# A change to a kernel

A Trainium2 kernel in raw Bass. Each change is traced through the code before it is run; then its result is given, and at the end why.

## The inputs

The reference program's inputs, by name, type and shape:

~~~text
x: float32 [100000, 64]
src: int32 [25000]
dst: int32 [25000]
edge_attr_3: float32 [25000, 3]
edge_weight: float32 [25000]
L0_gnn_w_proj: float32 [4, 64, 64]
L0_gnn_radial_score: float32 [4, 64]
L0_gnn_tangential_score: float32 [4, 64]
L0_gnn_radial_distance_scale: float32 []
L0_gnn_w_out: float32 [64, 64]
L1_gnn_nb_W: float32 [3, 64, 64]
L1_gnn_nb_b: float32 [3, 64]
L1_gnn_self_W: float32 [3, 64, 64]
L1_gnn_self_b: float32 [3, 64]
L1_gnn_att1_W: float32 [3, 128, 64]
L1_gnn_att1_b: float32 [3, 64]
L1_gnn_att2_W: float32 [3, 64, 1]
L1_gnn_att2_b: float32 [3, 1]
~~~

## The kernel

This version passes the check below. Parts that the changes do not touch are left out, as marked.

~~~python
from contextlib import ExitStack
import numpy as np
import concourse.bass as bass
from concourse import mybir
F32 = mybir.dt.float32
BF16 = mybir.dt.bfloat16
I32 = mybir.dt.int32
ALU = mybir.AluOpType
ACT = mybir.ActivationFunctionType
AX = mybir.AxisListType
ds = bass.ds
P = 128
N, F = 100000, 64
E = 25000
HEADS, LAYERS = 4, 3
H8 = 2 * HEADS
GAMMA, ZETA = -0.45, 1.05
LN_EPS = 1e-5
TE = 126
CARRY = TE
T = 200
HT = T // 2
SLOTS = T * TE
C = 4
NCH = T // C
RING = 5
DEEP = 24
ROWF = 2 * F + 1
GRP = 5
NG = T // GRP
EP_ = 125
PAIRS_IN = 2 * 16 * T // RING
ROWS_IN = PAIRS_IN + 16 * T // RING
SORT = 32768
SW = SORT // P
HALF = N // 2
OFFSET = 1 << 23
FLIP = -2147483648 + 32767
NOWHERE = 2.0e6
FAR = 1.0e6
T1 = 196
SL1 = T1 * P
RB1 = SL1 // 256
NC1 = T1 // C
USE_DST, USE_PUT, USE_POS = 0, 1, 2
LOW = -1.0e38
HUGE = 3.4028234663852886e38
HC = 8
KC = T // HC
SCAN = KC * TE
RW = 8
DCH = 96
DB = NCH
DA = DCH - DB
TAILP = (N - P * RW * DCH) // (2 * RW)
assert P * RW * DCH + 2 * RW * TAILP == N
def build(nc, a, out):
    ctx = ExitStack()
    with ctx:
        def sb(name, shape, dt=F32):
            return ctx.enter_context(nc.sbuf_tensor(name, shape, dt))
        def sem(name):
            return ctx.enter_context(nc.semaphore(name))
        def dram(name, shape, dt=F32):
            return nc.dram_tensor(name, shape, dt, kind="Internal").ap()
        def at(ap, offset, pattern):
            return bass.AP(tensor=ap.tensor, offset=offset, ap=pattern)
        key_d = dram("keys", (2, SORT))
        e_d = dram("edge_rows", (E, ROWF))
        dstf_d = dram("dst_float", (E, 1))
        NTROW = 128 + T * 128 + 128
        node_d = dram("tile_nodes", (2, NTROW))
        flag_d = dram("tile_flags", (2, 2, T))
# ... lines 74 to 84 left out
        S = regs[:, :].bitcast(BF16).rearrange("p (t e) -> p t e", e=P)
# ... lines 86 to 91 left out
        KA, KB = b1[:, 0:512], b1[:, 512:1024]
        NI = b1[:, 1024:1536].bitcast(I32)
        NF = b1[:, 1536:2048]
        EI = b1[:, 2048:2560].bitcast(I32)
        T1t, T2t = b1[:, 2560:3072], b1[:, 3072:3584]
        SG = b1[:, 4352:4368]
        PI = b1[:, 4368:4369].bitcast(I32)
        PB = b1[:, 4369:4376].bitcast(I32)
        TR = b1[0:HT, 4400:4400 + 512].bitcast(I32)
# ... lines 101 to 105 left out
        ND = ndf[:, 0:254].rearrange("r (q j) -> r q j", j=127)
# ... lines 107 to 109 left out
        NE = b1[0:HT, 9080:9080 + 252].rearrange("r (q j) -> r q j", j=126)
        NLt = b1[0:HT, 9600:9602]
        FUt = b1[0:HT, 9602:9604]
        NX = ndf[0:RB1, 254:512]
        NXr = b2[0:RB1, 2000:2258]
        EX, EXr = b2[0:RB1, 2300:2556], b2[0:RB1, 2600:2856]
        NP, EP = b2[0:RB1, 2900:3158], b2[0:RB1, 3200:3456]
        SC, SN = b2[0:RB1, 3500:3756], b2[0:RB1, 3800:4056]
        FULL = b2[0:RB1, 4060:4061]
        N48 = b2[0:RB1, 4061:4062]
        SMB = b2[0:RB1, 4100:4228].bitcast(BF16)
        PIX = [b2[0:RB1, 4300 + k * RB1:4300 + (k + 1) * RB1] for k in range(2)]
        PADT = b1[0:1, 9700:9828]
        INIT = b1[0:100, 10000:11000]
        node = [sb("node0", [P, T])]
        scat_i = [sb(f"scat_i{o}", [P, n_], I32) for o, n_ in enumerate((T, T1))]
        own_i = sb("own_i", [P, T1], I32)
        far_i = sb("far_i", [P, T1], I32)
# ... lines 128 to 131 left out
        G = sb("G", [P, 2, C, 2, F])
        XC = sb("XC", [P, 2, C, 2, F])
        SQ = sb("SQ", [P, 2, C, 2, F])
        VS = sb("VS", [P, 2, C, F])
        TS = sb("TS", [P, 2, C, F])
# ... lines 137 to 141 left out
        GR = regs[:, 0:DEEP * 8 * F].rearrange("p (r c d f) -> p r c d f", c=C, d=2, f=F)
        ROW = b2[:, 6000:6000 + 2 * C * ROWF].rearrange("p (b c f) -> p b c f", b=2, f=ROWF)
        DT = [regs[0:F + 1, k * GRP * P:(k + 1) * GRP * P] for k in range(2)]
        SE = sb("SE", [P, T, 2])
        Zs = [t_[:, :, :, :, :].rearrange("p b c d f -> p (b c d f)").rearrange("p (c h f) -> p c h f", c=C, f=F) for t_ in (G, XC)]
        ZTs = [SQ[:, :, :, :, :].rearrange("p b c d f -> p (b c d f)"), den[:, 1024:2048]]
        LGP = regs[:, 9480:9480 + T * H8]
        BT = den[:, 3200:4000].rearrange("p (t h) -> p t h", h=HEADS)
        NB = [den[:, k * 512:(k + 1) * 512].rearrange("p (t e) -> p t e", e=P) for k in range(2)]
        STg = [den[:, 2048 + k * 512:2560 + k * 512].rearrange("p (t e) -> p t e", e=P) for k in range(2)]
        IDS = den[0:64, 0:SCAN + 2]
        SQn = den[0:64, 0:SCAN]
        SAME = regs[0:64, 0:SCAN + 1]
        NEG = regs[0:64, 3160:3160 + SCAN + 1]
        SL = regs[0:64, 6320:6320 + SCAN]
        SP_ = regs[0:64, 9480:9480 + SCAN]
# ... lines 158 to 160 left out
        FLS = den[0:F, 4000:4400].rearrange("f (t k) -> f t k", k=2)
        AF, AB, BF_, BB = [den[0:F, k * 200:(k + 1) * 200] for k in range(4)]
        CF = den[0:F, 1024:1424].rearrange("f (k t) -> f k t", k=2)
        CT = den[0:HT, 1424:1680].rearrange("r (q f) -> r q f", f=F)
        FLB = [sb(f"FLB{o}", [F, 2, T]) for o in range(1)]
# ... lines 166 to 170 left out
        TAB = regs[:, 9500:9884].bitcast(BF16).rearrange("p (k j) -> p k j", k=3)
        four = lambda ap: ap.rearrange("p c d f -> p (c d) f")
        LR = [[regs[:, 6400 + b * 768 + n_ * 256:6656 + b * 768 + n_ * 256].rearrange("p (k f) -> p k f", f=F) for n_ in range(3)] for b in range(2)]
# ... lines 174 to 177 left out
        QI = [regs[:, 11880 + k * T1:11880 + (k + 1) * T1].bitcast(I32) for k in range(3)]
        far_r = regs[:, 12468:12468 + T1]
        ER = regs[0:RB1, 12670:12798].bitcast(BF16).rearrange("r (q j) -> r q j", q=2)
        FT = [den[:, b * 256:(b + 1) * 256] for b in range(2)]
        F12 = [den[:, 512 + b * 512:1024 + b * 512] for b in range(2)]
        HH = [den[:, 1536 + b * 256:1792 + b * 256] for b in range(2)]
        RB = [XC[:, b, 0:2].rearrange("p c d f -> p (c d f)").bitcast(BF16) for b in range(2)]
        OH = [SQ[:, b, 0:2].rearrange("p c d f -> p (c d f)").bitcast(BF16) for b in range(2)]
        PICK = [den[:, 1024 + k * 256:1280 + k * 256] for k in range(C)]
        Z = [den[:, 2048 + b * 256:2304 + b * 256].rearrange("p (k f) -> p k f", f=F) for b in range(2)]
        MR, PF, PB_, MT, DEGR = [den[0:RB1, 2560 + k * 256:2816 + k * 256] for k in range(5)]
        B1, B2, CARF, CARB = [den[0:1, 3840 + k * 100:3840 + k * 100 + RB1] for k in range(4)]
        X2 = den[0:1, 4240:4242]
        SUM = [G[:, b, 0:2].rearrange("p c d f -> p (c d) f") for b in range(2)]
# ... lines 192 to 198 left out
        farf = sb("farf", [P, T1])
        steps = sb("steps", [P, 256])
        row_of = sb("row_of", [P, 1])
        perm_i = [perm0, VAL1[:, :].bitcast(I32)]
        posv = VAL0[:, :]
        smr = sb("smr", [RB1, 257])
        SWAP = sb("SWAP", [P, P])
# ... lines 206 to 218 left out
        bank = [ctx.enter_context(nc.psum_tensor(f"bank{i}", [P, 512], F32)) for i in range(8)]
        s = {}
        def signal(name):
            if name not in s:
                s[name] = sem(name)
            return s[name]
# ... lines 225 to 239 left out
        def staged(n, stages):
            for i in range(n + max(lag for lag, _ in stages)):
                for lag, fn in stages:
                    if 0 <= i - lag < n:
                        fn(i - lag)
        def flat8(t_, b):
            return t_[:, b].rearrange("p c d f -> p (c d f)")
        def pair_major(t_):
            return t_[:, 0:T1].rearrange("p (c h q) -> p q h c", q=2, h=2)
        def by_pair(t_):
            return t_.rearrange("p (q h) f -> p q h f", h=2)
        def by_half(t_):
            return t_.rearrange("p (h q) f -> p q h f", h=2)
        def early(c):
            return isinstance(c, int) and c < 2
        def tiles(c, shift=0):
            return slice(c * C + shift, c * C + shift + C) if isinstance(c, int) else ds(c * C + shift, C)
        def one(c, k):
            return slice(c * C + k, c * C + k + 1) if isinstance(c, int) else ds(c * C + k, 1)
        def bc(ap, n):
            return ap.unsqueeze(len(ap.shape)).broadcast_to([*ap.shape, n])
        ctx.enter_context(nc.allow_non_contiguous_dma(reason="columns of flags, biases and ends of tiles"))
        block = ctx.enter_context(nc.Block())
        def dense_rows(ap, c):
            if isinstance(c, int):
                return ap[0:P * RW * DCH, :].rearrange("(p c r) f -> c p r f", c=DCH, r=RW)[c]
            return ap[0:P * RW * DCH, :].rearrange("(p c r) f -> c p r f", c=DCH, r=RW)[ds(c, 1)].rearrange("o p r f -> (o p) r f")
        def dense_tail(ap, u):
            return ap[P * RW * DCH:N, :].rearrange("(p u r) f -> u p r f", u=2, r=RW)[u]
        dBuf = list(zip(dX, dC, dQ))
        assert all(len(range(k, DA + 2, 3)) == (DA + 2) // 3 for k in range(3))
        RUN_A, RUN_B = ("da", 0, 0), ("da", DA + 2, (DA + 2) // 3)
        LOOP_A, LOOP_B = ("dl", 0, 0), ("dl", DB, DB // 2)
        def dense_stores(k):
            return len(range(k, DA + 2, 3))
        def dense_first(v, tag, c, k, n, j, buf):
            X_, C_, _ = buf[k]
            v.wait_ge(signal(f"{tag[0]}_in{k}"), (j + (tag[2] + 1)) * 16)
            v.tensor_reduce(dstat[0:n, k, 0], X_[0:n], AX.X, ALU.add)
            v.drain()
            v.scalar_tensor_tensor(C_[0:n], dstat[0:n, k, 0].unsqueeze(2).broadcast_to([n, RW, F]), -1.0 / F,
                                   X_[0:n], ALU.mult, ALU.add).then_inc(signal(f"{tag[0]}_cen"), 1)
        def dense_second(v, tag, c, k, n, buf):
            v.wait_ge(signal(f"{tag[0]}_sq"), c + (tag[1] + 1))
            v.tensor_reduce(dstat[0:n, k, 1], buf[k][2][0:n], AX.X, ALU.add).then_inc(signal(f"{tag[0]}_var"), 1)
        def dense_third(v, tag, c, k, n, buf):
            X_, C_, _ = buf[k]
            v.wait_ge(signal(f"{tag[0]}_std"), c + (tag[1] + 1))
            v.reciprocal(dstat[0:n, k, 2], dstat[0:n, k, 2])
            v.drain()
            v.scalar_tensor_tensor(C_[0:n], C_[0:n], 0.0,
                                   dstat[0:n, k, 2].unsqueeze(2).broadcast_to([n, RW, F]), ALU.max, ALU.mult)
            v.drain()
            v.tensor_tensor(X_[0:n], X_[0:n], C_[0:n], ALU.add).then_inc(signal(f"{tag[0]}_done"), 1)
        def dense_square(s_, tag, c, k, n, buf):
            s_.wait_ge(signal(f"{tag[0]}_cen"), c + (tag[1] + 1))
            s_.activation(buf[k][2][0:n], buf[k][1][0:n], ACT.Square).then_inc(signal(f"{tag[0]}_sq"), 1)
        def dense_root(s_, tag, c, k, n, buf):
            s_.wait_ge(signal(f"{tag[0]}_var"), c + (tag[1] + 1))
            s_.activation(dstat[0:n, k, 2], dstat[0:n, k, 1], ACT.Sqrt, bias=eps_c[0:n, :], scale=1.0 / F).then_inc(signal(f"{tag[0]}_std"), 1)
        def dense_sp(sp, tag, src, dst):
            t_ = tag
            def load(c, k, j):
                if j is not None:
                    sp.wait_ge(signal(f"{t_[0]}_out{k}"), (j + t_[2]) * 16)
                if isinstance(c, int) and c >= DA:
                    sp.dma_start(dX[k][0:TAILP], dense_tail(src, c - DA)).then_inc(signal(f"{t_[0]}_in{k}"), 16)
                else:
                    sp.dma_start(dX[k], dense_rows(src, c)).then_inc(signal(f"{t_[0]}_in{k}"), 16)
            def store(c, k):
                sp.wait_ge(signal(f"{t_[0]}_done"), c + (t_[1] + 1))
                if isinstance(c, int) and c >= DA:
                    sp.dma_start(dense_tail(dst, c - DA), dX[k][0:TAILP]).then_inc(signal(f"{t_[0]}_out{k}"), 16)
                else:
                    sp.dma_start(dense_rows(dst, c), dX[k]).then_inc(signal(f"{t_[0]}_out{k}"), 16)
            for c in range(3):
# ... lines 316 to 327 left out
        def dense_dve(v, tag):
            t_, parts = tag, lambda c: P if not isinstance(c, int) or c < DA else TAILP
            dense_first(v, t_, 0, 0, P, 0, dBuf)
            dense_first(v, t_, 1, 1, P, 0, dBuf)
# ... lines 332 to 345 left out
        def dense_act(s_, tag):
            t_, parts = tag, lambda c: P if not isinstance(c, int) or c < DA else TAILP
            dense_square(s_, t_, 0, 0, P, dBuf)
            turns = (DA - 1) // 3
            with s_.Fori(0, turns) as j:
                for k in range(3):
                    dense_square(s_, t_, j * 3 + k + 1, (k + 1) % 3, P, dBuf)
                    dense_root(s_, t_, j * 3 + k, k, P, dBuf)
            for c in range(3 * turns, DA + 2):
                if c + 1 < DA + 2:
                    dense_square(s_, t_, c + 1, (c + 1) % 3, parts(c + 1), dBuf)
                dense_root(s_, t_, c, c % 3, parts(c), dBuf)
        def pairs_sp(sp):
            for c in range(NCH + 1):
                if c < NCH:
                    b = c % 2
                    if c >= 2:
                        sp.wait_ge(signal(f"dl_out{b}"), 16 * (c // 2))
                    sp.dma_start(dBuf[b][0], dense_rows(a["x"], c + DA)).then_inc(signal(f"dl_in{b}"), 16)
                if c:
                    e, b = c - 1, (c - 1) % 2
                    sp.wait_ge(signal("g_row"), e + 1)
                    sp.dma_start(at(e_d, e * C * ROWF, [[T * ROWF, EP_], [1, C * ROWF]]),
                                 ROW[0:EP_, b].rearrange("p c f -> p (c f)")).then_inc(signal(f"e_out{b}"), 16)
                    sp.wait_ge(signal("dl_done"), e + 1)
                    sp.dma_start(dense_rows(x1_d, e + DA), dBuf[b][0]).then_inc(signal(f"dl_out{b}"), 16)
            for b in range(2):
                sp.wait_ge(signal(f"dl_out{b}"), 16 * (NCH // 2))
        def norm_dve(v, tag, c, b, dtag, buf, rows):
            flat = lambda t_: t_[:, b].rearrange("p c d f -> p (c d) f")
            v.tensor_reduce(stat[:, b, 0], rows, AX.X, ALU.add)
            v.drain()
            v.scalar_tensor_tensor(flat(XC), bc(stat[:, b, 0], F), -1.0 / F, rows, ALU.mult, ALU.add).then_inc(signal(f"{tag}_cen"), 1)
            if c:
                dense_third(v, dtag, c - 1, 1 - b, P, buf)
            v.wait_ge(signal(f"{tag}_sq"), c + 1)
            v.tensor_reduce(stat[:, b, 1], flat(SQ), AX.X, ALU.add).then_inc(signal(f"{tag}_var"), 1)
            dense_first(v, dtag, c, b, P, c // 2, buf)
            v.wait_ge(signal(f"{tag}_std"), c + 1)
            v.reciprocal(stat[:, b, 2], stat[:, b, 2])
            v.drain()
            v.scalar_tensor_tensor(flat(XC), flat(XC), 0.0, bc(stat[:, b, 2], F), ALU.max, ALU.mult)
            v.drain()
        def norm_act(s_, tag, c, b, dtag, buf):
            if c:
                dense_root(s_, dtag, c - 1, 1 - b, P, buf)
            s_.wait_ge(signal(f"{tag}_cen"), c + 1)
            s_.activation(SQ[:, b], XC[:, b], ACT.Square).then_inc(signal(f"{tag}_sq"), 1)
            s_.wait_ge(signal(f"{tag}_var"), c + 1)
            s_.activation(stat[:, b, 2], stat[:, b, 1], ACT.Sqrt, bias=eps_c[:, :], scale=1.0 / F).then_inc(signal(f"{tag}_std"), 1)
            dense_square(s_, dtag, c, b, P, buf)
        def pair_need(c):
            return (32 * C) * (c // RING + 1)
        def rows_need(q):
            return PAIRS_IN + (16 * GRP) * (q // RING + 1)
        def pairs(ap):
            return ap.rearrange("p c f -> p (c f)")
        def build_S_sp(sp, tag, o):
            def step(c, b, j):
                if not early(c):
                    sp.wait_ge(signal(f"{tag}_made{b}"), j)
                off = 128 + c * 512
                src = node_d[o:o + 1, off:off + 512] if isinstance(c, int) else node_d[o:o + 1, ds(off, 512)]
                sp.dma_start(NB[b].rearrange("p t e -> p (t e)"), src.broadcast_to([P, 512])).then_inc(signal(f"{tag}_ids{b}"), 16)
            pipelined(sp, [(0, step)])
        def build_S_dve(v, tag, o):
            def step(c, b, j):
                v.wait_ge(signal(f"{tag}_ids{b}"), (j + 1) * 16)
                v.tensor_tensor(S[:, tiles(c), :], NB[b], bc(node[o][:, tiles(c)], P), ALU.is_equal).then_inc(signal(f"{tag}_made{b}"), 1)
            pipelined(v, [(0, step)])
            v.drain()
            v.tensor_copy(SE[:, :, :], S[:, :, TE:])
            v.drain().then_inc(signal(f"{tag}_S"), 1)
        def carry_dve(v, tag, i=0):
            nl, fu = FLB[0][:, 0, :], FLB[0][:, 1, :]
            m = T - 1
            v.wait_ge(signal(f"{tag}_fl_c"), NCH * (i + 1))
            v.tensor_tensor(AF, nl, fu, ALU.mult)
            v.tensor_tensor(AB[:, 0:m], nl[:, 0:m], fu[:, 1:T], ALU.mult)
            v.tensor_tensor(BF_[:, 0:m], nl[:, 0:m], FLS[:, 0:m, 1], ALU.mult)
            v.tensor_tensor(BB[:, 0:m], nl[:, 0:m], FLS[:, 1:T, 0], ALU.mult)
            v.memset(CF[:, :, :], 0.0)
            v.drain()
            v.tensor_tensor_scan(CF[:, 0, 1:T], AF[:, 0:m], BF_[:, 0:m], 0.0, ALU.mult, ALU.add)
            v.tensor_tensor_scan(CF[:, 1, 0:m][:, ::-1], AB[:, 0:m][:, ::-1], BB[:, 0:m][:, ::-1], 0.0, ALU.mult, ALU.add)
            v.drain().then_inc(signal(f"{tag}_carry"), 1)
            v.wait_ge(signal(f"{tag}_carry_t"), i + 1)
            v.tensor_copy(CT.rearrange("r q f -> r (q f)"), bank[0][0:HT, 0:256]).then_inc(signal(f"{tag}_carry"), 1)
        def carry_pe(pe, tag, i=0):
            pe.wait_ge(signal(f"{tag}_carry"), 2 * i + 1)
            for q in range(4):
                ins = pe.transpose(bank[0][0:HT, q * F:(q + 1) * F], CF[:, q // 2, (q % 2) * HT:(q % 2 + 1) * HT], ident[0:F, 0:F])
            ins.then_inc(signal(f"{tag}_carry_t"), 1)
        def carry_sp(sp, tag, big, i=0):
            sp.wait_ge(signal(f"{tag}_carry"), 2 * i + 2)
            for q in range(4):
                sp.dma_start(big[CARRY + q // 2:CARRY + q // 2 + 1, (q % 2) * HT:(q % 2 + 1) * HT, :], CT[:, q, :]).then_inc(signal(f"{tag}_carried"), 16)
        def L0_sp(sp):
            for h in range(H8):
# ... lines 445 to 448 left out
                sp.dma_start(IDS[rows, SCAN + 1:SCAN + 2], at(node_d, 128 + KC * 128, [[KC * 128, HC], [1, 1]])).then_inc(signal("scan_ids"), 16)
            for n_ in range(2):
                sp.wait_ge(signal("ends_up"), n_ + 1)
                sp.dma_start(crow[0:1, 0:320], ccol[0:64, 0:5]).then_inc(signal("ends_row"), 16)
                sp.wait_ge(signal("carry_row"), n_ + 1)
                sp.dma_start(ccol[0:64, 5:7], carr[0:1, 0:128]).then_inc(signal("carry_col"), 16)
            sp.dma_start(FLB[0][:, :, :], at(flag_d, 0, [[0, F], [1, 2 * T]])).then_inc(signal("flags"), 16)
            sp.wait_ge(signal("alpha_out"), 4)
            build_S_sp(sp, "s0", 0)
            carry_sp(sp, "m", big1)
        def L0_pool(g, top):
            def step(c, b, j):
                g.wait_ge(signal("n_rows"), c + 1)
                g.sem_inc(signal("turn"), 1)
                for k in range(C):
                    g.indirect_dma_start(x1_d, bass.IndirectOffsetOnAxis(ap=idx_s[:, b, k:k + 1], axis=0), G[:, b, k, 0, :], None,
                                         bounds_check=top, oob_is_err=False).then_inc(signal(f"n_out{b}"), 16)
            pipelined(g, [(0, step)])
            for b in range(2):
                g.wait_ge(signal(f"n_out{b}"), 16 * C * (NCH // 2))
            g.sem_inc(signal("x1_fixed"), 1)
        def segment_ends(v, data, op0, op1, first, mask):
            v.tensor_tensor_scan(SP_, mask[:, 0:SCAN], data, first, op0, op1)
            v.tensor_tensor_scan(SQn[:, ::-1], mask[:, 1:SCAN + 1][:, ::-1], data[:, ::-1], first, op0, op1)
            v.drain()
            v.tensor_copy(ccol[0:64, 0:1], SP_[:, SCAN - 1:SCAN])
            v.tensor_copy(ccol[0:64, 1:2], SQn[:, 0:1]).then_inc(signal("ends_up"), 1)
        def row_carry(v, n_, is_max):
            R = crow[0:1, 0:320].rearrange("o (q k) -> o q k", k=5)
            last, frst, lp, ln_, full = [R[:, :, k] for k in range(5)]
            m = 63
            A_, B_ = carr[0:1, 128:192], carr[0:1, 192:256]
            A2_, B2_ = carr[0:1, 256:320], carr[0:1, 320:384]
            O = carr[0:1, 0:128].rearrange("o (q k) -> o q k", k=2)
            first = LOW if is_max else 0.0
            v.wait_ge(signal("ends_row"), 16 * (n_ + 1))
            v.memset(O, first)
            v.tensor_tensor(A_[:, 0:m], lp[:, 1:64], full[:, 0:m], ALU.mult)
            v.tensor_tensor(A2_[:, 0:m], ln_[:, 0:m], full[:, 1:64], ALU.mult)
            if is_max:
# ... lines 489 to 495 left out
                op0, op1 = ALU.add, ALU.max
            else:
                v.tensor_tensor(B_[:, 0:m], lp[:, 1:64], last[:, 0:m], ALU.mult)
                v.tensor_tensor(B2_[:, 0:m], ln_[:, 0:m], frst[:, 1:64], ALU.mult)
# ... lines 500 to 503 left out
            v.drain().then_inc(signal("carry_row"), 1)
            v.wait_ge(signal("carry_col"), 16 * (n_ + 1))
        def L0_dve(v):
            v.wait_ge(signal("e_in"), 16 * 3)
            for c in range(NCH):
                b = c % 2
                v.wait_ge(signal(f"ring{c % RING}"), pair_need(c))
                rows = GR[:, c % DEEP]
                norm_dve(v, "g", c, b, LOOP_A, dBuf, rows.rearrange("p c d f -> p (c d) f"))
# ... lines 513 to 555 left out
            for q in range(4):
                n_ = min(8, KC - 8 * q)
                v.wait_ge(signal("sm_back"), q + 1)
                B = bank[4 + q % 2][0:TE, 0:n_ * 64].rearrange("p (k r h c) -> p k r h c", r=2, h=HEADS, c=HC)
# ... lines 560 to 567 left out
            def weigh(c, b, j):
                if not early(c):
                    v.wait_ge(signal("m_tp"), c - 1)
                v.tensor_tensor(Zs[b], big1[:, tiles(c), :].unsqueeze(2).broadcast_to([P, C, HEADS, F]),
                                bc(BT[:, tiles(c), :], F), ALU.mult).then_inc(signal("m_z"), 1)
# ... lines 573 to 575 left out
            def guard(c, b, j):
                v.wait_ge(signal("n_sum"), c + 1)
                x_ = bank[b][:, 0:C * F]
                hi, lo = pairs(VS[:, b]), SQ[:, b].rearrange("p c d f -> p (c d f)")[:, 0:C * F]
                v.tensor_scalar(hi, x_, 0.0, HUGE, ALU.max, ALU.min)
                v.tensor_scalar(lo, x_, 0.0, -HUGE, ALU.min, ALU.max)
                v.drain()
                v.tensor_tensor(hi, hi, lo, ALU.add).then_inc(signal("n_safe"), 1)
            def renew(c, b, j):
                v.wait_ge(signal("n_proj"), c + 1)
                if not early(c):
                    v.wait_ge(signal(f"n_out{b}"), j * (16 * C))
                v.tensor_tensor(G[:, b, :, 0, :], bank[4 + b][:, 0:C * F].rearrange("p (c f) -> p c f", f=F), big2[:, tiles(c), :], ALU.add)
                v.tensor_copy(idx_s[:, b, :], scat_i[0][:, tiles(c)])
                v.drain().then_inc(signal("n_rows"), 1)
            pipelined(v, [(0, guard), (2, renew)])
        def L0_act(s_):
# ... lines 593 to 597 left out
            def rows_t(q):
                b = q % 2
                s_.wait_ge(signal("d_tp"), q + 1)
                if q >= 2:
                    s_.wait_ge(signal("d_lg"), q - 1)
                s_.activation(DT[b][:, 0:3 * P], bank[2 * b][0:F + 1, 0:3 * P], ACT.Copy)
                s_.activation(DT[b][:, 3 * P:5 * P], bank[2 * b + 1][0:F + 1, 0:2 * P], ACT.Copy).then_inc(signal("d_ev"), 1)
            def logits(q):
                s_.wait_ge(signal("d_lg"), q + 1)
                s_.activation(LGPk[:, q % GRP * GRP:(q % GRP + 1) * GRP, :, q // GRP],
                              bank[4 + q % 2][:, 0:GRP * H8].rearrange("p (k h) -> p k h", h=H8), ACT.Copy).then_inc(signal("lg_ready"), 1)
            LGPk = LGP.rearrange("p (k h c) -> p k h c", k=KC, h=H8)
            staged(NG, [(0, rows_t), (1, logits)])
            SLk = SL.rearrange("q (k e) -> q k e", e=TE)
            for q in range(7):
                n_ = min(4, KC - 4 * q)
                s_.wait_ge(signal("sm_t"), q + 1)
                s_.activation(SLk[:, 4 * q:4 * q + n_, :], bank[q % 2][0:64, 0:n_ * P].rearrange("q (k e) -> q k e", e=P)[:, :, 0:TE], ACT.Copy).then_inc(signal("sm_in"), 1)
            s_.wait_ge(signal("sm_sub"), 1)
            s_.activation(SL, SL, ACT.Exp).then_inc(signal("sm_exp"), 1)
            def out_t(c, b, j):
                s_.wait_ge(signal("m_tp"), c + 1)
                s_.activation(ZTs[b][:, 0:512], bank[2 * b][:, :], ACT.Copy)
                s_.activation(ZTs[b][:, 512:1024], bank[2 * b + 1][:, :], ACT.Copy).then_inc(signal("m_ev"), 1)
            def out_v(c, b, j):
                s_.wait_ge(signal("m_mm"), c + 1)
                s_.activation(pairs(VS[:, b]), bank[4 + b][:, 0:C * F], ACT.Copy, scale=1.0 / HEADS).then_inc(signal("m_v"), 1)
                s_.activation(big1[:, tiles(c), :], bank[4 + b][:, 0:C * F].rearrange("p (c f) -> p c f", f=F), ACT.Copy, scale=1.0 / HEADS)
            pipelined(s_, [(0, out_t), (1, out_v), (2, lambda c, b, j: ends_act(s_, "m", c, b, j))])
            def widen(c, b, j):
                if not early(c):
                    s_.wait_ge(signal("n_sum"), c - 1)
                    s_.sem_inc(signal("turn"), 1)
                s_.activation(STg[b], S[:, tiles(c), :], ACT.Copy).then_inc(signal("n_st"), 1)
            def out_g(c, b, j):
                s_.wait_ge(signal("n_tp"), c + 1)
                s_.activation(pairs(TS[:, b]), bank[2 + b][:, 0:C * F], ACT.Copy).then_inc(signal("n_gt"), 1)
            s_.wait_ge(signal("m_carry_t"), 1)
            pipelined(s_, [(0, widen), (1, out_g)])
        def ends_act(s_, tag, c, b, j, base=0):
            s_.wait_ge(signal(f"{tag}_fl"), c + (base + 1))
            s_.sem_inc(signal("turn"), 1)
            s_.activation(FLS[:, tiles(c), :], bank[6 + b][0:F, 0:2 * C].rearrange("f (c k) -> f c k", k=2), ACT.Copy).then_inc(signal(f"{tag}_fl_c"), 1)
        def ends_pe(pe, tag, ready, c, b, j, base=0, base2=0):
            pe.wait_ge(signal(ready), c + (base + 1))
            if not early(c):
                pe.wait_ge(signal(f"{tag}_fl_c"), c + (base2 - 1))
            pe.sem_inc(signal("turn"), 1)
            for k in range(C):
                ins = pe.matmul(bank[6 + b][0:F, 2 * k:2 * k + 2], VS[:, b, k, :], SE[:, one(c, k), :].rearrange("p o k -> p (o k)"), start=True, stop=True)
            ins.then_inc(signal(f"{tag}_fl"), 1)
        def L0_pe(pe):
            def turn(q):
                b = q % 2
                pe.wait_ge(signal(f"ring{q % RING}"), rows_need(q))
                if q >= 2:
                    pe.wait_ge(signal("d_ev"), q - 1)
                for k in range(GRP):
                    ins = pe.transpose(bank[2 * b + k // 3][0:F + 1, (k % 3) * P:(k % 3 + 1) * P], big[:, q * GRP + k, 0:F + 1], ident[:, :])
                ins.then_inc(signal("d_tp"), 1)
            def score(q):
                b = q % 2
                pe.wait_ge(signal("d_ev"), q + 1)
                if q >= 2:
                    pe.wait_ge(signal("lg_ready"), q - 1)
                for k in range(GRP):
                    ins = pe.matmul(bank[4 + b][:, k * H8:(k + 1) * H8], DT[b][:, k * P:(k + 1) * P], A2[0:F + 1, :], start=True, stop=True)
                ins.then_inc(signal("d_lg"), 1)
# ... lines 666 to 685 left out
            def turn_z(c, b, j):
                pe.wait_ge(signal("m_z"), c + 1)
                for q in range(2):
                    for k in range(C):
                        ins = pe.transpose(bank[2 * b + q][:, k * P:(k + 1) * P], Zs[b][:, k, 2 * q:2 * q + 2, :].rearrange("p h f -> p (h f)"), ident[:, :])
                ins.then_inc(signal("m_tp"), 1)
            def project(c, b, j):
                pe.wait_ge(signal("m_ev"), c + 1)
                for k in range(C):
                    for q in range(2):
                        ins = pe.matmul(bank[4 + b][:, k * F:(k + 1) * F], ZTs[b][:, q * 512 + k * P:q * 512 + (k + 1) * P], wm[:, q, :],
                                        start=(q == 0), stop=(q == 1))
                ins.then_inc(signal("m_mm"), 1)
# ... lines 699 to 701 left out
            def total(c, b, j):
                pe.wait_ge(signal("n_st"), c + 1)
                for k in range(C):
                    ins = pe.matmul(bank[b][:, k * F:(k + 1) * F], STg[b][:, k, :], big1[:, one(c, k), :].rearrange("p o f -> p (o f)"), start=True, stop=True)
                ins.then_inc(signal("n_sum"), 1)
            def turn_g(c, b, j):
                pe.wait_ge(signal("n_safe"), c + 1)
                for q in range(C // 2):
                    ins = pe.transpose(bank[2 + b][:, q * P:(q + 1) * P], pairs(VS[:, b, 2 * q:2 * q + 2, :]), ident[:, :])
                ins.then_inc(signal("n_tp"), 1)
            def out_proj(c, b, j):
                pe.wait_ge(signal("n_gt"), c + 1)
                if not early(c):
                    pe.wait_ge(signal("n_rows"), c - 1)
                for q in range(C // 2):
                    ins = pe.matmul(bank[4 + b][:, q * P:(q + 1) * P], pairs(TS[:, b, 2 * q:2 * q + 2, :]), wo[:, :], start=True, stop=True)
                ins.then_inc(signal("n_proj"), 1)
            pe.wait_ge(signal("m_carried"), 16 * 4)
            pipelined(pe, [(0, total), (1, turn_g), (2, out_proj)])
        def order1_tiles_sp(sp):
            sp.wait_ge(signal("decoded1"), 1)
            sp.dma_start(at(same_d, 0, [[256, RB1], [1, 256]]), SMB).then_inc(signal("flags1"), 16)
            sp.dma_start(cross_d, smr[48:49, 256:257]).then_inc(signal("flags1"), 16)
        def ring_need(use, i):
            k = i % RING
            return ROWS_IN + (16 * C) * (use * len(range(k, NC1, RING)) + i // RING + 1)
        def ahead(g, use, order, issue):
            for i, c in enumerate(order):
                landed = signal(f"ring{i % RING}")
                if i >= RING:
                    g.wait_ge(landed, ring_need(use, i - RING))
                for u in range(C * c, C * c + C):
                    issue(u).then_inc(landed, 16)
        def ahead_done(eng, use):
            for k in range(RING):
                eng.wait_ge(signal(f"ring{k}"), ROWS_IN + (16 * C) * ((use + 1) * len(range(k, NC1, RING))))
        FORWARD, REVERSED = list(range(NC1)), list(range(NC1))[::-1]
        def order_of(l):
            return REVERSED if l else FORWARD
        def half_need(b, l, i):
            return 16 * (l * len(range(b, NC1, 2)) + i // 2 + 1)
        def L1_pool(g, top):
            ahead(g, USE_POS, FORWARD, lambda u: g.indirect_dma_start(
                DCc[:, u:u + 1], None, pos_d, bass.IndirectOffsetOnAxis(ap=far_i[:, u:u + 1], axis=0), bounds_check=top, oob_is_err=False))
            ahead_done(g, USE_POS)
            g.sem_inc(signal("pos_in"), 1)
            for c in range(NC1):
# ... lines 749 to 751 left out
                for k in range(C):
                    for d, ix in enumerate((own_i, far_i)):
                        grp, u = d * C + k, tile_of(c, k)
                        g.indirect_dma_start(G[:, b, grp // 2, grp % 2, :], None, x1_d, bass.IndirectOffsetOnAxis(ap=ix[:, u:u + 1], axis=0),
                                             bounds_check=top, oob_is_err=False).then_inc(signal(f"h_in{b}"), 16)
            g.wait_ge(signal("pos_split"), 1)
            for c in range(NC1):
# ... lines 759 to 765 left out
            for c in range(NC1):
                b = c % 2
                g.wait_ge(signal("q2_fin"), c + 1)
                for k in range(C):
                    u = tile_of(c, k)
                    g.indirect_dma_start(out, bass.IndirectOffsetOnAxis(ap=scat_i[1][:, u:u + 1], axis=0), SUM[b][:, k, :], None,
                                         bounds_check=top, oob_is_err=False).then_inc(signal(f"f_out{b}"), 16)
            for b in range(2):
                g.wait_ge(signal(f"f_out{b}"), 16 * C * len(range(b, NC1, 2)))
        def sums_of(ap, c):
            return ap[C * P * c:C * P * (c + 1), :].rearrange("(k e) f -> e k f", e=P)
        def tile_of(c, grp):
            return C * c + 2 * (grp % 2) + grp // 2
        def L1_sp(sp):
# ... lines 780 to 810 left out
            for l in range(LAYERS):
                def spread(c, l=l):
                    b = c % 2
                    if l or c >= 2:
                        sp.wait_ge(signal("o_hot"), l * NC1 + c - 1)
                    sp.dma_start(RB[b], row_d[:, C * P * c:C * P * (c + 1)].broadcast_to([P, C * P])).then_inc(signal(f"o_ids{b}"), 16)
                def store(c, l=l):
                    sp.wait_ge(signal("q_out"), l * NC1 + c + 1)
                    sp.dma_start(sums_of(xt_d[l], c), TS[:, c % 2]).then_inc(signal(f"q_stored{c % 2}"), 16)
                def load(c):
                    b = c % 3
                    if c >= 3:
                        sp.wait_ge(signal("q2_fin"), c - 2)
                    sp.dma_start(LR[b][0].rearrange("p k f -> p (k f)"), base_d[c]).then_inc(signal(f"q2_ld{b}"), 16)
                    for n_ in range(2):
                        sp.dma_start(LR[b][1 + n_], sums_of(xt_d[n_], c)).then_inc(signal(f"q2_ld{b}"), 16)
                if l < 2:
                    staged(NC1, [(0, spread), (5, store)])
                    for b in range(2):
                        sp.wait_ge(signal(f"q_stored{b}"), 16 * len(range(b, NC1, 2)) * (l + 1))
                    sp.sem_inc(signal("table"), 1)
                else:
                    for b in range(2):
                        sp.wait_ge(signal(f"h_stored{b}"), 16 * len(range(b, NC1, 2)))
                    staged(NC1, [(0, spread), (2, load)])
        def L1_dve(v):
# ... lines 837 to 883 left out
            for l in range(LAYERS):
                rowsum_dve(v, l)
                aggregate_dve(v, l)
                if l < 2:
                    v.wait_ge(signal("s_bt"), NC1 * (l + 1))
                    for c in REVERSED:
                        lo, hi = 2 * P * c, 2 * P * (c + 1)
                        v.drain()
                        v.tensor_tensor_scan(ownT[:, lo:hi][:, ::-1], sameB[:, lo + 1:hi + 1][:, ::-1], ownT[:, lo:hi][:, ::-1],
                                             ownT[:, hi:hi + 1] if c < NC1 - 1 else 0.0, ALU.mult, ALU.max).then_inc(signal("h_own"), 1)
        def rowsum_dve(v, l):
            v.wait_ge(signal("r_sig"), l + 1)
# ... lines 896 to 899 left out
            def both(i0, i1):
                v.tensor_tensor_scan(PF, smr[:, 0:256], MT, i0, ALU.mult, ALU.add)
                v.tensor_tensor_scan(PB_[:, ::-1], smr[:, 1:257][:, ::-1], MT[:, ::-1], i1, ALU.mult, ALU.add)
                return v.drain()
# ... lines 904 to 948 left out
        def aggregate_dve(v, l):
            def hot(c):
                v.wait_ge(signal(f"o_ids{c % 2}"), half_need(c % 2, l, c))
                if c >= 2:
                    v.wait_ge(signal("o_mm"), l * NC1 + c - 1)
                v.tensor_scalar(OH[c % 2], RB[c % 2], row_of[:, 0:1], None, ALU.is_equal).then_inc(signal("o_hot"), 1)
# ... lines 955 to 967 left out
            def scan(c):
                lo, hi = 2 * P * c, 2 * P * (c + 1)
                if c:
                    v.wait_ge(signal("s_scan"), l * NC1 + c)
                v.wait_ge(signal("z_t"), l * NC1 + c + 1)
                v.tensor_tensor_scan(ownT[:, lo:hi], sameB[:, lo:hi], bank[c % 2][:, 0:256], ownT[:, lo - 1:lo] if c else 0.0, ALU.mult, ALU.add).then_inc(signal("s_scan"), 1)
                if c == NC1 - 1:
                    v.drain().then_inc(signal("s_last"), 1)
                    v.wait_ge(signal("s_swap"), l + 1)
                    v.scalar_tensor_tensor(ownT[:, hi - 1:hi], bank[6][:, 480:481], crossB[:, 0:1], ownT[:, hi - 1:hi], ALU.mult, ALU.add)
                    v.drain().then_inc(signal("s_last"), 1)
            def final(c):
                b, d = c % 2, c % 3
                v.wait_ge(signal(f"q2_ld{d}"), 48 * (c // 3 + 1))
                v.tensor_tensor(LR[d][1], LR[d][1], LR[d][2], ALU.add)
                v.wait_ge(signal("s_bt"), l * NC1 + c + 1)
                if c >= 2:
                    v.wait_ge(signal(f"f_out{b}"), 16 * C * (c // 2))
                v.tensor_tensor(SUM[b], bank[6 + b][:, 0:256].rearrange("p (k f) -> p k f", f=F), LR[d][0], ALU.add)
                v.drain()
                v.tensor_tensor(by_pair(SUM[b]), by_pair(SUM[b]), by_half(LR[d][1]), ALU.add).then_inc(signal("q2_fin"), 1)
# ... lines 989 to 993 left out
                def fill(i, l=l, order=order):
                    c, b = order[i], i % 2
                    if l == 0:
                        norm_act(s_, "h", c, b, LOOP_B, bBuf)
                        s_.wait_ge(signal("h_xc"), c + 1)
                        s_.activation(far[:, C * c:C * c + C, :].rearrange("p k f -> p (k f)"), flat8(XC, b)[:, 256:512], ACT.Copy).then_inc(signal("h_cc"), 1)
                    s_.wait_ge(signal("h_t"), l * NC1 + i + 1)
                    if l == 0:
                        s_.activation(ownT[:, 256 * c:256 * c + 256], bank[b][:, 0:256], ACT.Copy)
                    s_.activation(FT[b], bank[b][:, 256:512], ACT.Copy).then_inc(signal("h_e1"), 1)
                def e2(i, l=l):
                    b = i % 2
                    s_.wait_ge(signal("h_m1"), l * NC1 + i + 1)
                    s_.activation(F12[b][:, 0:256], bank[2 + b][:, 0:256], ACT.Relu, bias=bias1[:, 0, l:l + 1])
                    s_.activation(F12[b][:, 256:512], bank[2 + b][:, 256:512], ACT.Relu, bias=bias1[:, 1, l:l + 1]).then_inc(signal("h_e2"), 1)
                def e3(i, l=l):
                    b = i % 2
                    s_.wait_ge(signal("h_m2"), l * NC1 + i + 1)
                    if l or i >= 2:
                        s_.wait_ge(signal("h_m3"), l * NC1 + i - 1)
                    s_.activation(HH[b], bank[4 + b][:, 0:256], ACT.Relu, bias=bias2[:, l:l + 1]).then_inc(signal("h_e3"), 1)
# ... lines 1015 to 1024 left out
                def rows(c, l=l):
                    b = c % 2
                    s_.wait_ge(signal("s_bt"), l * NC1 + c + 1)
                    if l or c >= 2:
                        s_.wait_ge(signal(f"q_stored{b}"), half_need(b, l, c) - 16)
                    s_.activation(by_half(TS[:, b]), by_pair(bank[6 + b][:, 0:256].rearrange("p (k f) -> p k f", f=F)), ACT.Copy).then_inc(signal("q_out"), 1)
                if l < 2:
                    staged(NC1, [(0, rows)])
        def L1_pe(pe):
# ... lines 1034 to 1038 left out
            for l in range(LAYERS):
                order = order_of(l)
                def turn(i, l=l, order=order):
# ... lines 1042 to 1048 left out
                    else:
                        pe.wait_ge(signal(f"ring{i % RING}"), ring_need(USE_POS + l, i))
                        for q in range(2):
                            ins = pe.transpose(bank[b][:, (2 + q) * P:(3 + q) * P], far[:, C * c + 2 * q:C * c + 2 * q + 2, :].rearrange("p h f -> p (h f)"), ident[:, :])
                    ins.then_inc(signal("h_t"), 1)
                def m1(i, l=l, order=order):
                    c, b = order[i], i % 2
                    pe.wait_ge(signal("h_e1"), l * NC1 + i + 1)
                    if l:
                        pe.wait_ge(signal("h_own"), (l - 1) * NC1 + i + 1)
                    if l or i >= 2:
                        pe.wait_ge(signal("h_e2"), l * NC1 + i - 1)
                    pe.matmul(bank[2 + b][:, 0:256], wb[:, 0, l, :], ownT[:, 256 * c:256 * c + 256], start=True, stop=True)
                    pe.matmul(bank[2 + b][:, 256:512], wb[:, 1, l, :], FT[b], start=True, stop=True).then_inc(signal("h_m1"), 1)
                def m2(i, l=l):
                    b = i % 2
                    pe.wait_ge(signal("h_e2"), l * NC1 + i + 1)
                    if l or i >= 2:
                        pe.wait_ge(signal("h_e3"), l * NC1 + i - 1)
                    pe.matmul(bank[4 + b][:, 0:256], at1[:, 0, l, :], F12[b][:, 0:256], start=True, stop=False)
                    pe.matmul(bank[4 + b][:, 0:256], at1[:, 1, l, :], F12[b][:, 256:512], start=False, stop=True).then_inc(signal("h_m2"), 1)
                def m3(i, l=l, order=order):
                    c = order[i]
                    pe.wait_ge(signal("h_e3"), l * NC1 + i + 1)
                    pe.matmul(bank[6][0:RB1, 0:256], at2[:, l, 48 - c:48 - c + RB1], HH[i % 2], start=(i == 0), stop=(i == NC1 - 1)).then_inc(signal("h_m3"), 1)
# ... lines 1074 to 1086 left out
                def bring(c, l=l):
                    b = c % 2
                    pe.wait_ge(signal("o_hot"), l * NC1 + c + 1)
                    if c >= 2:
                        pe.wait_ge(signal("o_val"), l * NC1 + c - 1)
                    for k in range(C):
                        for part in range(3):
                            ins = pe.matmul(bank[2 + 2 * b + k // 2][:, (k % 2) * 256:(k % 2) * 256 + 256], OH[b][0:RB1 + 1, k * P:(k + 1) * P],
                                            TAB[0:RB1 + 1, part, :], start=(part == 0), stop=(part == 2))
                    ins.then_inc(signal("o_mm"), 1)
                def turn_z(c, l=l):
                    b = c % 2
                    pe.wait_ge(signal("z_done"), l * NC1 + c + 1)
                    if c >= 2:
                        pe.wait_ge(signal("s_scan"), l * NC1 + c - 1)
                    for q in range(2):
                        ins = pe.transpose(bank[b][:, q * P:(q + 1) * P], Z[b][:, 2 * q:2 * q + 2, :].rearrange("p h f -> p (h f)"), ident[:, :])
                    ins.then_inc(signal("z_t"), 1)
# ... lines 1105 to 1120 left out
        def _(sp):
# ... lines 1122 to 1143 left out
            sp.wait_ge(signal("floats_made"), 1)
            sp.dma_start(dstf_d[0:full * SW, :].rearrange("(p j) w -> p (j w)", j=SW), NF[0:full, 0:SW]).then_inc(signal("tables_out"), 16)
            sp.dma_start(dstf_d[full * SW:E, :].rearrange("(p j) w -> p (j w)", p=1), NF[full:full + 1, 0:part]).then_inc(signal("tables_out"), 16)
            sp.dma_start(pos_d.rearrange("(p j) w -> p (j w)", p=100), INIT).then_inc(signal("tables_out"), 16)
            sp.wait_ge(signal("sorted"), 1)
# ... lines 1149 to 1168 left out
        def _(v):
# ... lines 1170 to 1209 left out
            def exchange(cur, oth, d):
                x = cur.rearrange("p (g t d) -> p g t d", t=2, d=d)
                y = oth.rearrange("p (g t d) -> p g t d", t=2, d=d)
                v.drain()
                v.tensor_tensor(y[:, :, 0, :], x[:, :, 0, :], x[:, :, 1, :], ALU.min)
                v.tensor_tensor(y[:, :, 1, :], x[:, :, 0, :], x[:, :, 1, :], ALU.max)
                return oth, cur
# ... lines 1217 to 1304 left out
            v.wait_ge(signal("tiles_turned"), 2)
            halves = lambda b_: b_[:, 0:T1].rearrange("p (q h c) -> p q h c", q=2, h=2)
            v.tensor_scalar(pair_major(own_i), halves(bank[5]), float(N - 1), None, ALU.min)
            v.tensor_copy(pair_major(scat_i[1]), halves(bank[3]))
            v.tensor_copy(pair_major(perm_i[1]), halves(bank[4]))
            flags = [bank[5][0:1, 200 + k * RB1:200 + (k + 1) * RB1] for k in range(3)]
            v.tensor_copy(link[:, :], flags[0])
# ... lines 1312 to 1333 left out
        def _(s_):
            s_.wait_ge(signal("scores_t"), 1)
            s_.activation(wT, bank[6][0:F, :], ACT.Copy).then_inc(signal("scores_c"), 1)
            s_.wait_ge(signal("scores_t"), 2)
            s_.activation(A2[0:F, :], bank[7][0:F, 0:H8], ACT.Copy).then_inc(signal("scores_c"), 1)
            L0_act(s_)
            L1_act(s_)
        @block.tensor
        def _(pe):
# ... lines 1343 to 1363 left out
            for o_, t_, r_ in ((bank[3][0:RB1, 0:258], NX, NXr), (bank[4][0:RB1, 0:256], EX, EXr)):
                pe.matmul(o_, PIX[0], t_, start=True, stop=False)
                ins = pe.matmul(o_, PIX[1], r_, start=False, stop=True)
            ins.then_inc(signal("laid1"), 1)
            pe.wait_ge(signal("decoded"), 1)
            for n_, t_ in enumerate((NTt, SIt, Et)):
                for h in range(2):
                    ins = pe.transpose(bank[n_][:, h * HT:(h + 1) * HT], t_[:, h, :], ident[0:HT, 0:HT])
            ins.then_inc(signal("tiles_turned"), 1)
            pe.wait_ge(signal("decoded1"), 1)
            for n_, t_ in enumerate((SC, EP, NP[:, 1:257])):
                for q in range(2):
                    pe.transpose(bank[3 + n_][:, q * RB1:(q + 1) * RB1], t_[:, q * P:(q + 1) * P], ident[0:RB1, 0:RB1])
            for n_, t_ in enumerate((smr[:, 0:1], FULL, smr[:, 256:257])):
                ins = pe.matmul(bank[5][0:1, 200 + n_ * RB1:200 + (n_ + 1) * RB1], t_, ident[0:RB1, 0:RB1], start=True, stop=True)
            ins.then_inc(signal("tiles_turned"), 1)
            L0_pe(pe)
            L1_pe(pe)
        @block.gpsimd
        def _(g):
            top = g.to_reg(N - 1)
            for o in range(2):
                g.iota(EI[:, o * SW:(o + 1) * SW], [[1, SW]], base=0, channel_multiplier=SW)
            g.iota(PI, [[0, 1]], base=0, channel_multiplier=1)
            g.iota(posn, [[P, T1]], base=0, channel_multiplier=1)
            g.iota(stepn, [[1, 256]], base=0, channel_multiplier=0)
            g.memset(ident[:, :], 0.0)
            g.memset(SWAP[:, :], 0.0)
            for k in range(2):
                g.memset(PIX[k], 0.0)
            g.drain()
            g.tensor_copy(posv, posn)
            g.tensor_copy(steps[:, :], stepn)
            g.affine_select(ident[:, :], ident[:, :], [[-1, P]], ALU.not_equal, 1.0, base=0, channel_multiplier=1)
            g.affine_select(SWAP[:, 0:F], SWAP[:, 0:F], [[-1, F]], ALU.not_equal, 1.0, base=-F, channel_multiplier=1)
            g.affine_select(SWAP[:, F:P], SWAP[:, F:P], [[-1, F]], ALU.not_equal, 1.0, base=0, channel_multiplier=1)
            g.affine_select(PIX[0][:, 0:49], PIX[0][:, 0:49], [[-1, 49]], ALU.not_equal, 1.0, base=0, channel_multiplier=1)
            g.affine_select(PIX[1], PIX[1], [[1, RB1]], ALU.not_equal, 1.0, base=-146, channel_multiplier=1)
            g.drain().then_inc(signal("iotas"), 1)
            g.wait_ge(signal("e_in"), 16 * 3)
            for c in range(NCH):
                landed = signal(f"ring{c % RING}")
                if c >= RING:
                    g.wait_ge(landed, pair_need(c - RING))
                if c >= DEEP:
                    g.wait_ge(signal("g_row"), c - DEEP + 1)
                for k in range(C):
                    for d in range(2):
                        g.indirect_dma_start(GR[:, c % DEEP, k, d, :], None, a["x"],
                                             bass.IndirectOffsetOnAxis(ap=by_e[d][:, c * C + k:c * C + k + 1], axis=0),
                                             bounds_check=top, oob_is_err=False).then_inc(landed, 16)
            g.wait_ge(signal("indices_ready"), 1)
            g.wait_ge(signal("tables_out"), 16 * 3)
            g.wait_ge(signal("nodes_out"), 16 * 5)
            g.wait_ge(signal("flags1"), 32)
            for b in range(2):
                g.wait_ge(signal(f"e_out{b}"), 16 * (NCH // 2))
            for q in range(NG):
                landed = signal(f"ring{q % RING}")
                if q >= RING:
                    g.wait_ge(landed, rows_need(q - RING))
                for t in range(q * GRP, (q + 1) * GRP):
                    g.indirect_dma_start(big[:, t, :], None, e_d, bass.IndirectOffsetOnAxis(ap=perm0[:, t:t + 1], axis=0),
                                         bounds_check=top, oob_is_err=False).then_inc(landed, 16)
            for k in range(RING):
                g.wait_ge(signal(f"ring{k}"), ROWS_IN)
            ahead(g, USE_DST, FORWARD, lambda u: g.indirect_dma_start(
                farf[:, u:u + 1], None, dstf_d, bass.IndirectOffsetOnAxis(ap=perm_i[1][:, u:u + 1], axis=0), bounds_check=top, oob_is_err=False))
            ahead(g, USE_PUT, FORWARD, lambda u: g.indirect_dma_start(
                pos_d, bass.IndirectOffsetOnAxis(ap=scat_i[1][:, u:u + 1], axis=0), posv[:, u:u + 1], None, bounds_check=top, oob_is_err=False))
            ahead_done(g, USE_PUT)
            g.tensor_copy(far_i[:, :], farf[:, :])
            g.drain()
            L0_pool(g, top)
            L1_pool(g, top)
mid_side, end_side = [], []
_INS = ["x", "src", "dst", "edge_weight", "L0_gnn_w_proj", "L0_gnn_radial_score", "L0_gnn_tangential_score",
        "L0_gnn_radial_distance_scale", "L0_gnn_w_out", "L1_gnn_nb_W", "L1_gnn_nb_b", "L1_gnn_self_W",
        "L1_gnn_self_b", "L1_gnn_att1_W", "L1_gnn_att1_b", "L1_gnn_att2_W", "L1_gnn_att2_b"]
def kernel(**inputs):
    import concourse.bacc as bacc
    from concourse.bass_utils import run_bass_kernel_spmd
    nc = bacc.Bacc("TRN2", target_bir_lowering=False, num_devices=1)
    arrays, a = {}, {}
    for name in _INS:
        value = np.ascontiguousarray(inputs[name])
        if value.ndim == 0:
            value = value.reshape(1)
        arrays["in_" + name] = value
        a[name] = nc.dram_tensor("in_" + name, value.shape, mybir.dt.from_np(value.dtype), kind="ExternalInput").ap()
    out = nc.dram_tensor("out_0", (N, F), F32, kind="ExternalOutput").ap()
    del mid_side[:], end_side[:]
    build(nc, a, out)
    r = run_bass_kernel_spmd(nc, [arrays], core_ids=[0])
    return r.results[0]["out_0"]
~~~

## The check

Each version is built for the chip and then run in the instruction-level simulator with its race detector on. The run must end, and the outputs must be finite and agree with the reference within bounds. A version can fail by a data race, a semaphore race, a deadlock, NaN or inf, wrong values, a read of memory that it has not written, or a refusal by the build. The simulator fills memory that was never written with NaN and refuses most reads of bytes that still belong to an earlier tile. The race detector takes semaphore waits and drains, with what follows from them, as order. Queue order serves between TensorE's matmuls and transposes, except in the row-tile case below; on another engine it does not order a compute instruction's write after an earlier compute instruction's read, whatever the distance. It also counts as data races, when nothing orders them, two engines on one PSUM bank and 32-partition quadrant, reads included; two matmuls from different row tiles of one tiling mode into one bank and quadrant; and two Pool instructions in which different Q7 cores both read or both write the same 16 partitions, the cores being counted from each operand's start partition. A wait on an engine's compute instruction covers its earlier compute instructions. Most reads of SBUF or PSUM bytes last written under another tensor's name are refused, padding included.

## Change 1, to the kernel above

~~~diff
--- before.py
+++ after.py
@@ -31,6 +31,7 @@
 EP_ = 125
 PAIRS_IN = 2 * 16 * T // RING
 ROWS_IN = PAIRS_IN + 16 * T // RING
+FIRST = 49
 SORT = 32768
 SW = SORT // P
 HALF = N // 2
@@ -396,8 +397,10 @@
             dense_square(s_, dtag, c, b, P, buf)
         def pair_need(c):
             return (32 * C) * (c // RING + 1)
+        def first_in(k, n_=FIRST):
+            return PAIRS_IN + (16 * C) * len(range(k, n_, RING))
         def rows_need(q):
-            return PAIRS_IN + (16 * GRP) * (q // RING + 1)
+            return first_in(q % RING) + (16 * GRP) * (q // RING + 1)
         def pairs(ap):
             return ap.rearrange("p c f -> p (c f)")
         def build_S_sp(sp, tag, o):
@@ -1414,6 +1417,19 @@
                                              bounds_check=top, oob_is_err=False).then_inc(landed, 16)
             g.wait_ge(signal("indices_ready"), 1)
             g.wait_ge(signal("tables_out"), 16 * 3)
+            def fetch_dst(c0, c1):
+                for c in range(c0, c1):
+                    landed = signal(f"ring{c % RING}")
+                    if c - c0 >= RING:
+                        g.wait_ge(landed, first_in(c % RING, c - RING + 1) if c0 == 0 else ring_need(USE_DST, c - RING))
+                    for u in range(C * c, C * c + C):
+                        g.indirect_dma_start(farf[:, u:u + 1], None, dstf_d, bass.IndirectOffsetOnAxis(ap=perm_i[1][:, u:u + 1], axis=0),
+                                             bounds_check=top, oob_is_err=False).then_inc(landed, 16)
+            for k in range(RING):
+                g.wait_ge(signal(f"ring{k}"), PAIRS_IN)
+            fetch_dst(0, FIRST)
+            for k in range(RING):
+                g.wait_ge(signal(f"ring{k}"), first_in(k))
             g.wait_ge(signal("nodes_out"), 16 * 5)
             g.wait_ge(signal("flags1"), 32)
             for b in range(2):
@@ -1426,9 +1442,7 @@
                     g.indirect_dma_start(big[:, t, :], None, e_d, bass.IndirectOffsetOnAxis(ap=perm0[:, t:t + 1], axis=0),
                                          bounds_check=top, oob_is_err=False).then_inc(landed, 16)
             for k in range(RING):
-                g.wait_ge(signal(f"ring{k}"), ROWS_IN)
-            ahead(g, USE_DST, FORWARD, lambda u: g.indirect_dma_start(
-                farf[:, u:u + 1], None, dstf_d, bass.IndirectOffsetOnAxis(ap=perm_i[1][:, u:u + 1], axis=0), bounds_check=top, oob_is_err=False))
+                g.wait_ge(signal(f"ring{k}"), first_in(k) + 16 * T // RING)
             ahead(g, USE_PUT, FORWARD, lambda u: g.indirect_dma_start(
                 pos_d, bass.IndirectOffsetOnAxis(ap=scat_i[1][:, u:u + 1], axis=0), posv[:, u:u + 1], None, bounds_check=top, oob_is_err=False))
             ahead_done(g, USE_PUT)
~~~

### Trace

1. The hunks, in order.
 - Hunk 1 adds `FIRST = 49`, a Python constant.
 - Hunk 2 adds `first_in(k, n_)` and changes `rows_need(q)`. It touches the thresholds on semaphores `ring0`..`ring4` that Pool and PE wait for.
 - Hunk 3 adds `fetch_dst` on Pool, after `indices_ready` and `tables_out`. It gathers from `dstf_d` into `farf` through `perm_i[1]`, incrementing `ring*`, with a wait for `PAIRS_IN` before it and for `first_in(k)` after it.
 - Hunk 4 drops the `ahead(g, USE_DST, ...)` call after the row gathers and raises the wait after the rows to `first_in(k) + 16 * T // RING`.

2. Constants. `PAIRS_IN` = 2*16*200/5 = 1280. There are 50 pair chunks, ten per ring, each worth 8 DMAs x 16 = 128, which gives 1280. `ROWS_IN` = 1280 + 640 = 1920. `NC1` = 196/4 = 49, so `FIRST` equals `NC1`. `fetch_dst(0, 49)` therefore covers u = 0..195, every column of `farf` [P, 196]. The removed `ahead` covered the same 49 chunks, so no column is left unfetched for `g.tensor_copy(far_i[:, :], farf[:, :])`.

3. `first_in`. `len(range(k, 49, 5))` is 10 for k = 0..3 (k=3 ends at 48) and 9 for k = 4 (ends at 44). So `first_in` is 1920 for rings 0..3 and 1856 for ring 4. Each chunk is four DMAs of 16, that is 64, and the fetch adds 640 or 576. The counts agree with the thresholds.

4. Does `fetch_dst` pace itself correctly? Trips c = 0..4 have no wait of their own, but the loop before it waits every ring up to 1280, so all pair DMAs have landed.
 - c=5 waits `first_in(0, 1)` = 1280 + 64 = 1344, exactly chunk 0 complete.
 - c=9 waits `first_in(4, 5)` = 1344 on ring 4, chunk 4 complete.
 - c=27 waits `first_in(2, 23)`: range(2,23,5) has 2,7,12,17,22, so 1280 + 320 = 1600, chunk 22 complete.
 - c=48 waits `first_in(3, 44)`: 3..43 is 9 entries, 1856, chunk 43 complete.

 Only one chunk per ring is ever in flight. The Trainium skill's DMA page warns that two DMAs in flight sharing a semaphore make partial counts ambiguous. Here each wait asks for the full sum of everything issued on that ring, so no later DMA can stand in for an earlier one.

5. Can fetch increments satisfy an older waiter early? DVE waits `ring{c % RING}` for `pair_need(c)`, at most 128*10 = 1280. The fetch is issued only after Pool has itself seen 1280 on all five rings. A DVE wait met while fetch counts arrive is met after its own pair chunk has landed. That order holds through Pool's wait.

6. Can fetch increments satisfy the row waits? PE waits in `turn` for `rows_need(q)`. For q=0 this is now 1920 + 80 = 2000. The old 1280 + 80 = 1360 would have been met by fetch counts, but the function was altered along with them. q=4: 1856 + 80 = 1936. q=39: ring 4, 1856 + 80*8 = 2496. q=38: ring 3, 1920 + 640 = 2560. Before any row gather Pool waits `first_in(k)` on every ring, so the fetch is finished and 2000 needs the five row gathers of q=0. Pool's own `rows_need(q - RING)` uses the same numbers. Any hidden caller of `rows_need` gets the same function; a hidden direct wait on `ROWS_IN` in the left-out parts of L0_dve or L0_pe cannot be judged here.

7. Handover to the later passes. The last row wait is 1920 + 640 = 2560 on rings 0..3 and 1856 + 640 = 2496 on ring 4. The first PUT chunk on ring 0 is reused at i=5, waiting `ring_need(1, 0)` = 1920 + 64*(10 + 0 + 1) = 2624, which is 2560 + 64. On ring 4, i=9 waits `ring_need(1, 4)` = 1920 + 64*(9 + 1) = 2560, which is 2496 + 64. `ring_need` with `use` = 1 counts one earlier full pass; that pass has merely moved ahead of the rows. `ahead_done(g, USE_PUT)` and the PE wait `ring_need(USE_POS + l, i)` in L1 keep their totals.

8. Is `dstf_d` filled before the earlier gather? SP writes it in two DMAs counted on `tables_out`, and the `pos_d` fill is the third. Pool waits `tables_out` for 48 before `fetch_dst`, which is the full sum, so all three have landed. The skipped waits (`nodes_out`, `flags1`, `e_out*`) count stores to other DRAM tensors in the printed lines (`same_d`, `cross_d`, `e_d`; the node stores are left out). None of those is `dstf_d`.

9. Is `perm_i[1]` written before the earlier gather? DVE writes it in `v.tensor_copy(pair_major(perm_i[1]), halves(bank[4]))`, after `tiles_turned` reaches 2. Before the change Pool had also waited for `e_out`, which follows `g_row` and thus the DVE work in L0. Its increment stands among left-out lines, so its place relative to that copy is not visible. The printed lines give no sign that it precedes the copy.

10. Does `farf` suffer from moving? It is its own tensor, `sb("farf", [P, T1])`, no slice of `regs`, `den` or `b1`, so an early write overlaps nothing else. Indices above the bound `top` skip a write, since `oob_is_err=False`; any fill for such slots is in left-out lines and its order cannot be seen. The printed reader is the Pool copy to `far_i`, which follows `ahead_done` and so every fetch.

11. Could the added waits hang? `PAIRS_IN` on each ring needs only pair gathers Pool has already issued. `first_in` needs only the fetch itself. `indices_ready` and `tables_out` preceded these points before as well, and the latter waits follow in the same order. DVE and SP need pair gathers, already issued, to raise `g_row` and `e_out`. No cycle forms.

12. Operands of the moved gather are those of the removed one: a `[P, 1]` column of `farf`, an I32 offset column, and `dstf_d` as source, issued from Pool. The DMA page of the Trainium skill assigns indirect DMAs to GPSIMD, so the engine stays legal. The `else ring_need(USE_DST, ...)` branch is never taken, since c0 = 0.

13. Weighing. Every ring threshold sums exactly, old waiters cannot be met early, and no wait lacks its increments. The riskiest new access is the earlier indirect read through `perm_i[1]` into `farf`; among the visible lines closing it are `g.wait_ge(signal("indices_ready"), 1)` and `tables_out` at 48, with the place of the `indices_ready` increment unseen. If that failed, the outcome would be a data race. The forecast is that the version passes.

Verdict before the run: it passes the check (chance of passing: 80 in 100).

### Result

The version passed the check. It also gave the right result on a Trainium2 chip.

## Why change 1 passed

A near version failed with a semaphore race:

~~~text
SemaphoreRace: PE (I-12129) waits for semaphore $172 ring0 >= 2560, which can be met by Pool (I-19129) (incremented it to 2496), Pool (I-19130) (incremented it to 2512), Pool (I-19131) (incremented it to 2528), Pool (I-19132) (incremented it to 2544), Pool (I-19133) (incremented it to 2560) and also by Pool (I-19129) (incremented it to 2496), Pool (I-19130) (incremented it to 2512), Pool (I-19131) (incremented it to 2528), Pool (I-19132) (incremented it to 2544), Pool (I-19133) (incremented it to 2560), Pool (I-19163) (incremented it to 2576), Pool (I-19164) (incremented it to 2592), Pool (I-19165) (incremented it to 2608), Pool (I-19166) (incremented it to 2624), Pool (I-19184) (incremented [cut]
~~~

From that version to this one:

~~~diff
--- before.py
+++ after.py
@@ -1443,5 +1443,5 @@
                                          bounds_check=top, oob_is_err=False).then_inc(landed, 16)
             for k in range(RING):
-                g.wait_ge(signal(f"ring{k}"), ROWS_IN)
+                g.wait_ge(signal(f"ring{k}"), first_in(k) + 16 * T // RING)
             ahead(g, USE_PUT, FORWARD, lambda u: g.indirect_dma_start(
                 pos_d, bass.IndirectOffsetOnAxis(ap=scat_i[1][:, u:u + 1], axis=0), posv[:, u:u + 1], None, bounds_check=top, oob_is_err=False))
~~~

The place most easily broken is the handover on `ring0`..`ring4` from row gathers to the `USE_PUT` pass. Moving the fetch ahead of the rows raises rings 0 to 3 to 1280 + 640 = 1920 and ring 4 to 1856 before any row is issued. `ROWS_IN` is 1920, so as a wait after the rows it no longer means that the rows have landed: rings 0 to 3 meet it already.

The near version kept `g.wait_ge(signal(f"ring{k}"), ROWS_IN)`. Its last `ring0` row chunk, q = 35, takes the count from 2480 to 2560 (the message's 2496 to 2560, I-19129 to I-19133). The four that follow, I-19163 to I-19166, up to 2624, are likely the first `USE_PUT` chunk. PE waits for `rows_need(35)` = 1920 + 640 = 2560, which those later increments could help to meet. The rule, that an increment which a wait did not count must be ordered after the wait or after the DMA increments that it counted, is the checker's; the DMA page of the Trainium skill gives the hardware reason for two in-flight DMAs sharing a semaphore.

Here `first_in(k) + 16 * T // RING` asks for 2560, or 2496 on ring 4, before a PUT is issued. In the kernel before the change, `ROWS_IN` was the exact row total, and that protected PE.

The trace in hindsight. Steps 3, 6 and 7 decided it: totals of 1920 and 1856 after the fetch, `rows_need` raised to match, and the last row wait at 2560 or 2496. Step 7 recorded that wait but did not say what it guards, namely PE's last row waits against PUT increments; step 13 named `perm_i[1]` as the riskiest access instead.

Step 9 left open, on left-out lines, whether `indices_ready` follows the copy into `perm_i[1]`, and step 10 whether a fill of `farf` is ordered. The pass settles for the checker that neither access races. Step 6's doubt about a hidden wait on `ROWS_IN` is settled likewise. The right result on the chip shows no harm in that run.

To carry over. When a pass of DMAs on shared semaphores is moved ahead of another, recompute every later wait on them, including the closing wait before the next pass: an old total may already be met, letting the next pass's increments reach a wait meant for the earlier one.
